# A change to a kernel

A Trainium2 kernel in raw Bass. Each change is traced through the code before it is run; then its result is given, and at the end why.

## The inputs

The reference program's inputs, by name, type and shape:

~~~text
x: float32 [8, 192, 48, 48]
L0_conv_in_proj_w: float32 [768, 192]
L0_conv_conv_w: float32 [384, 1, 3, 3]
L0_conv_conv_b: float32 [384]
L0_conv_x_proj_w: float32 [4, 44, 384]
L0_conv_dt_w: float32 [4, 384, 12]
L0_conv_dt_b: float32 [4, 384]
L0_conv_A_logs: float32 [1536, 16]
L0_conv_Ds: float32 [1536]
L0_conv_ln_w: float32 [384]
L0_conv_ln_b: float32 [384]
L0_conv_out_proj_w: float32 [192, 384]
L1_conv_w_qkv: float32 [576, 192]
L1_conv_b_qkv: float32 [576]
L1_conv_w_dw: float32 [576, 1, 3, 3]
L1_conv_b_dw: float32 [576]
L1_conv_w_proj: float32 [192, 192]
L1_conv_b_proj: float32 [192]
L1_conv_temperature: float32 [4, 1, 1]
~~~

## The kernel

This version passes the check below. Parts that the changes do not touch are left out, as marked.

~~~python
from contextlib import ExitStack
import numpy as np
import concourse.bass as bass
from concourse import mybir
F32 = mybir.dt.float32
BF16 = mybir.dt.bfloat16
ALU = mybir.AluOpType
ACT = mybir.ActivationFunctionType
ds = bass.ds
NB, C, H, W = 8, 192, 48, 48
L = H * W
CP = 96
CT = C // CP
DI = 384
J = DI // 128
K, N, R = 4, 16, 12
CH = 8 * W
NC = L // CH
HP = H + 2
PAD = HP * HP
JC = J * CH
HEADS, HD = 4, 48
PAIRS = HEADS // 2
MT = L // 128
QC = 2 * CH
QT = 6
GN_OPS = 21
LN65536 = 16.0 * float(np.log(2.0))
U = 0
DTS = U + 2 * J * L
DT0 = (64, 0, 96, 32)
ROWS = 4
ROWB = DTS + L
ROWC = ROWB + 2 * ROWS * CH
Y = ROWC + 2 * ROWS * CH
XS = Y + J * L
NH = 4
DEL, DU, DBU, HB = (XS + i * JC for i in (0, 2, 4, 8))
SCAN_END = HB + NH * JC
# ... lines 40 to 57 stand in the diff
Z = J * L
SQ = 0
XN0 = Y + J * L
PADS = PAD + 4
V = 0
XP2 = V + PAIRS * L
XN1 = XP2 + 3 * PADS
AREA = SCAN_END + 2 * JC
X = AREA - CT * L
VT = X - MT * PAIRS * 128
KZ = VT - PAIRS * L
Q = KZ - PAIRS * L
PB = Q - 4 * QC
XPAD = J * L
XF = XPAD + PADS + 8
WCUR = XF + CT * L
KS = XN1 + CT * L
SUMS = KS + 10 * MT
assert SUMS + 128 <= PB
assert XN0 + CT * L <= X and XN1 + CT * L <= Q and WCUR + CT * 128 <= PB and STG + 2 * L <= XS
assert XF >= XPAD + L and XPAD == XP2 + L
def build(nc, t, out):
    ctx = ExitStack()
    with ctx:
        def sb(name, shape, dt=F32):
            return ctx.enter_context(nc.sbuf_tensor(name, shape, dt))
        def sem(name):
            return ctx.enter_context(nc.semaphore(name))
        w_in = sb("w_in", [CP, CT, 2 * DI])
        w_xp = sb("w_xp", [128, J, 2, 128])
        w_dt = sb("w_dt", [128, K, DI])
        ident = sb("ident", [128, 128])
        a_neg = sb("a_neg", [128, J, K, N])
        d_skip = sb("d_skip", [128, J, K])
        d_sum = sb("d_sum", [128, J, 2])
        d_diag = sb("d_diag", [128, J, 128])
        w_cv = sb("w_cv", [128, J, 9])
        b_cv = sb("b_cv", [128, J])
        b_dt = sb("b_dt", [128, J, K])
        ln_w = sb("ln_w", [128, J])
        ln_b = sb("ln_b", [128, J])
        w_out = sb("w_out", [128, J, C])
        gmat = sb("gmat", [CP, CP])
        mean_m = sb("mean_m", [128, 128])
        w_qkv = sb("w_qkv", [CP, CT, QT * 128])
        b_qkv = sb("b_qkv", [128, QT])
        w_dw = sb("w_dw", [128, QT, 9])
# ... lines 105 to 172 left out
        stored = sem("stored")
# ... lines 174 to 185 left out
        xp_dv = sem("xp_dv")
# ... lines 187 to 191 left out
        scan = sem("scan")
        dbus = sem("dbus")
        carry = sem("carry")
        hcs = sem("hcs")
# ... lines 196 to 202 left out
        yev = sem("yev")
        dp_mm = sem("dp_mm")
        dp_rd = sem("dp_rd")
        dp_a = sem("dp_a")
        dp_v = sem("dp_v")
# ... lines 208 to 211 left out
        cen = sem("cen")
# ... lines 213 to 216 left out
        nrm = sem("nrm")
        gate = sem("gate")
        o_mm = sem("o_mm")
        x1s = sem("x1s")
# ... lines 221 to 241 left out
        x2s = sem("x2s")
# ... lines 243 to 258 left out
        def wait_stored(e, b):
            e.wait_ge(stored, b * 16 + 16)
# ... lines 261 to 264 left out
        def snap(e, v):
            return v if isinstance(v, int) else e.snap(v)
        def conv_taps(e, base, i, done, src, dst, w, bias):
            base = snap(e, base + 18 * i)
# ... lines 269 to 284 left out
        def copy_vt(e, b, p, g):
            n = (min(4 * g + 4, MT) - 4 * g) * 128
            e.wait_ge(vt_mm, b * 10 + (5 * p + g + 1))
            e.activation(vt[:, p, 4 * g:min(4 * g + 4, MT)],
                         ps[:, 3 + g % 2, 0:n].rearrange("p (m c) -> p m c", c=128), ACT.Copy).then_inc(vt_ev, 1)
# ... lines 290 to 293 left out
        def walk(e, body):
            for k in range(K):
                last, nxt = ((k - 1, NC - 1) if k else None), ((k + 1, 0) if k < K - 1 else None)
                body(k, 0, 0, last, (k, 1))
                with e.Fori(0, 2) as cc:
                    c = e.snap(2 * cc)
                    body(k, c + 1, 1, (k, c), (k, c + 2))
                    body(k, c + 2, 0, (k, c + 1), (k, c + 3))
                body(k, NC - 1, 1, (k, NC - 2), nxt)
        def pos(k, c):
            return c * CH if k < 2 else (NC - 1) * CH - c * CH
# ... lines 305 to 313 left out
        def y_chunk(k, c):
            if k % 2 == 0:
                return y_v[:, :, ds(pos(k, c), CH)]
            return y_v.rearrange("p j (h w) -> p j w h", h=H)[:, :, ds(c * 8 if k < 2 else (NC - 1) * 8 - c * 8, 8), :]
        def y_psum(k):
            p = ps[:, 5:8, 0:CH]
            return p if k % 2 == 0 else p.rearrange("p j (w h) -> p j w h", w=8)
        @block.sync
        def _(e):
# ... lines 323 to 333 left out
            def c_group(g, k, c, q):
                before = ROWS * ((q + 2) % 4) + ROWS
                e.wait_ge(hcp, g * NP + (NP * (q // 2) + sum(n < before for n in POOL_N)))
                alone(e)
                e.wait_ge(c_ps, g * ND + (ND * (q // 2) + sum(n < before for n in DVE_N)))
                row_group(g, k, c, q, N, row_c, c_in)
            def scan_rows(b):
                for o in range(2):
                    e.wait_ge(xp_dv, b * 12 + (6 * o + 8))
# ... lines 343 to 348 left out
                b_group(e.snap(b * 24), 0, 0, 0)
                def body(k, c, par, last, nxt):
                    g = e.snap(b * 24 + (c + k * NC))
                    for q in range(4):
                        if q < 3:
                            b_group(g, k, c, q + 1)
                        elif nxt:
                            if nxt[0] != k and nxt[0] == 1:
                                e.wait_ge(rows_out[1], b * 16 + 16)
                                alone(e)
                            b_group(g + 1, *nxt, 0)
                        c_group(g, k, c, q)
                walk(e, body)
            def image(b, nxt):
# ... lines 363 to 366 left out
                e.dma_start(xf, t["x"][ds(nxt, 1)].rearrange("o (t p) l -> p (o t) l", p=CP)).then_inc(x_in, 16)
                e.wait_ge(x2s, b * 12 + 16)
                e.dma_start(out[ds(b, 1)].rearrange("o (t p) l -> p (o t) l", p=CP), x_v).then_inc(stored, 16)
# ... lines 370 to 373 left out
            e.wait_ge(stored, (NB + 1) * 16)
        @block.tensor
        def _(e):
# ... lines 377 to 394 left out
                if j:
                    e.wait_ge(in_ev, 3 * j)
                in_proj_tile(j)
            def front(b):
                for o in range(2):
                    e.wait_ge(gel if o == 0 else uwh, b * 3 + 3)
                    alone(e)
                    with e.Fori(0, 3) as cc:
                        for s in range(2):
                            e.wait_ge(xp_ev, b * 12 + cc * 2 + (6 * o + s + 1))
                            e.wait_ge(xp_dv, b * 12 + cc * 2 + (6 * o + s + 1))
                            for j in range(J):
                                m = e.matmul(ps[:, 2 * o + s, 0:CH], w_xp[:, j, o],
                                             u_v[:, o, j, ds(cc * 2 * CH + s * CH, CH)], start=j == 0, stop=j == J - 1)
                            m.then_inc(xp_mm, 1)
            def scan_phase(b):
                def delta_tile(k, c, j, bank=0):
                    e.matmul(ps[:, bank, 0:CH], w_dt[:, k, j * 128:(j + 1) * 128], dts[:, ds(pos(k, c), CH)],
                             start=True, stop=True).then_inc(dp_mm, 1)
                for j in range(J):
                    delta_tile(0, 0, j, 2 + j)
                for q in range(GM):
                    n, bank = ct_group(q)
                    for i in range(n):
                        o, t = divmod(8 * q + i, MT)
                        m = e.matmul(ps[:, bank, 64 * i:64 * i + 64], stage[:, o, t * 128:(t + 1) * 128],
                                     ident[0:4 * N, 0:4 * N], is_transpose=True)
                    m.then_inc(ct_mm, 1)
                e.wait_ge(ct_cp, b * GM + GM)
                def turn(g, m):
                    n, at, tt = turn_at(m)
                    if tt == 0:
                        e.wait_ge(scan, g * 48 + (3 + 3 * n + 3))
                    e.wait_ge(turn_cp, g * NT + (NT + at))
                    for j in range(J):
                        i = e.matmul(ps[:, 0, j * 128:(j + 1) * 128], hb[:, n % NH, j, tt * 128:(tt + 1) * 128],
                                     ident[:], is_transpose=True)
                    i.then_inc(turn_mm, 1)
                def turned_sum(g, m):
                    n, at, tt = turn_at(m)
                    e.wait_ge(turn_cp, g * NT + (NT + at + 1))
                    for j in range(J):
                        i = e.matmul(ps[:, 5 + j, tt * 128:(tt + 1) * 128], ht[:, tt, j * 128:(j + 1) * 128], ident[:],
                                     start=False, stop=False)
                    i.then_inc(turn_sum, 1)
                def state_sum(g, i):
                    if i in POOL_N:
# ... lines 442 to 450 stand in the diff
                    for i in SUM_ORDER:
                        if SUM_AT[i] == m and i in POOL_N:
                            state_sum(g, i)
                    if turn_at(m):
                        turn(g, m)
                    if turn_at(m - 1):
                        turned_sum(g, m - 1)
                    for i in SUM_ORDER:
                        if SUM_AT[i] == m and i in DVE_N:
# ... lines 460 to 480 stand in the diff
                                e.matmul(ps[:, 5 + j, 0:CH], d_diag[:, j], u_v[:, 0, j, ds(pos(k, c), CH)],
                                         start=False, stop=False)
                            else:
                                e.matmul(y_psum(k)[:, j], ident[:], y_chunk(k, c)[:, j], start=False, stop=False)
                walk(e, body)
                g = e.snap(b * 24 + 23)
                slot(g, N)
                slot(g, N + 1)
            def back(b):
                alone(e)
                with e.Fori(0, 3) as cc:
                    for s in range(2):
                        e.wait_ge(cen, b * 6 + cc * 2 + (s + 1))
                        for j in range(J):
                            m = e.matmul(ps[:, 6 + s, 0:CH], mean_m[:], y_v[:, j, ds(cc * 2 * CH + s * CH, CH)],
                                         start=j == 0, stop=j == J - 1)
                        m.then_inc(mu_mm, 1)
                with e.Fori(0, 3) as cc:
                    for s in range(2):
                        e.wait_ge(sqs, b * 6 + cc * 2 + (s + 1))
                        e.wait_ge(nrm, b * 18 + cc * 6 + (3 * s + 3))
                        for j in range(J):
                            m = e.matmul(ps[:, s, 0:CH], mean_m[:], sq_v[:, j, ds(cc * 2 * CH + s * CH, CH)],
                                         start=j == 0, stop=j == J - 1)
                        m.then_inc(var_mm, 1)
                e.wait_ge(xnz, b * 2 + 2)
                e.wait_ge(cen, b * 6 + 8)
                alone(e)
                with e.Fori(0, 3) as cc:
                    for s in range(2):
                        for j in range(J):
                            e.wait_ge(z_ge, b * 18 + cc * 6 + (3 * s + j + 1))
                            for k in range(CT):
                                m = e.matmul(ps[:, 2 + 3 * s + j, 0:CH], w_in[:, k, DI + j * 128:DI + (j + 1) * 128],
                                             xn0[:, k, ds(cc * 2 * CH + s * CH, CH)], start=k == 0, stop=k == CT - 1)
                            m.then_inc(z_mm, 1)
                e.wait_ge(z_ge, b * 18 + 24)
                alone(e)
                with e.Fori(0, 3) as cc:
                    for s in range(2):
                        e.wait_ge(gate, b * 18 + cc * 6 + (3 * s + 3))
                        for h in range(CT):
                            e.wait_ge(x1s, b * 12 + cc * 4 + (2 * s + h + 1))
                            for j in range(J):
                                m = e.matmul(ps[0:CP, 2 * s + h, 0:CH], w_out[:, j, h * CP:(h + 1) * CP],
                                             y_v[:, j, ds(cc * 2 * CH + s * CH, CH)], start=j == 0, stop=j == J - 1)
                            m.then_inc(o_mm, 1)
            def attention(b):
# ... lines 529 to 565 left out
                for p in range(PAIRS):
                    if p == 0:
# ... lines 568 to 573 left out
                        for c in range(NC):
# ... lines 575 to 579 left out
                    else:
                        e.wait_ge(ex, (b * 6 + 3) * 36 + 3)
                        group_sum(b + 1, 0, 0)
                        for c in range(NC):
# ... lines 584 to 604 left out
                    for c in range(3):
                        turn = e.snap(b * 6 + (c + 3 * p))
                        base = e.snap(turn * 36)
# ... lines 608 to 625 left out
                                             pb[:, w % 4, s * CH:(s + 1) * CH], start=m == 0, stop=m == MT - 1)
                            i.then_inc(pv, 1)
                        if p == 1:
                            e.wait_ge(ex, base + 3)
                            in_proj_tile(b * 3 + c + 3)
                        scores(0)
                        for m in range(MT):
                            if m + 1 < MT:
                                scores(m + 1)
                            values(2 * m)
                            values(2 * m + 1)
                e.wait_ge(o_ev, b * 6 + 7)
                row_sum(1, 0)
                row_sum(1, 1)
                for c in range(NC):
                    if c + 2 < NC:
                        row_sum(1, c + 2)
                    e.wait_ge(on, b * 12 + (6 + c + 1))
                    for h in range(CT):
                        e.wait_ge(x2s, b * 12 + (2 * c + h + 1))
                        for p in range(PAIRS):
                            m = e.matmul(ps[0:CP, 4 + 2 * (c % 2) + h, 0:CH], w_pr[:, p, h * CP:(h + 1) * CP],
                                         q_v[:, p, c * CH:(c + 1) * CH], start=p == 0, stop=p == PAIRS - 1)
                        m.then_inc(p_mm, 1)
            with e.Fori(0, NB) as b:
                for i, f in enumerate((front, scan_phase, back, attention)):
                    if i == 1:
                        wait_stored(e, b)
                        alone(e)
                    f(b)
                    barrier(e, b, i)
        @block.vector
        def _(e):
            e.memset(ones[:], 1.0).then_inc(prepared, 1)
            e.memset(eps5[:], 1e-5).then_inc(prepared, 1)
            e.memset(ntiny[:], -1e-24).then_inc(prepared, 1)
            e.memset(stiny[:], 65536e-24).then_inc(prepared, 1)
            e.memset(ln_shift[:], 0.5 * LN65536).then_inc(prepared, 1)
            e.wait_ge(consts, 16 * len(loads))
            e.memset(zeros[:], 0.0).then_inc(prepared, 1)
            e.scalar_tensor_tensor(out=t_neg[:], in0=t_all[:], scalar=-1.0, in1=t_all[:],
                                   op0=ALU.mult, op1=ALU.min).then_inc(prepared, 1)
            e.tensor_tensor(d_sum[:], d_skip[:, :, 0:2], d_skip[:, :, 2:4], ALU.add).then_inc(prepared, 1)
            e.wait_ge(prepared, 8)
            e.tensor_tensor(d_sum[:, :, 0], d_sum[:, :, 0], d_sum[:, :, 1], ALU.add).then_inc(prepared, 1)
            e.wait_ge(prepared, 9)
            for j in range(J):
# ... lines 673 to 679 stand in the diff
            def channel_stats(x):
                for k in range(CT):
                    for i in range(6):
                        e.bn_stats(gst[:, k, i], x[:, k, i * CH:(i + 1) * CH]).then_inc(gn_v, 1)
            def groupnorm(b, q, x, xn):
                g = snap(e, (b * 2 + q) * GN_OPS)
                e.wait_ge(gn_v, g + 12)
                alone(e)
                for k in range(CT):
                    e.bn_aggr(gmv[:, k], gst[:, k].rearrange("p a c -> p (a c)")).then_inc(gn_v, 1)
                e.wait_ge(gn_v, g + 14)
                e.wait_ge(gn_p, b * 4 + (2 * q + 1))
                e.tensor_tensor(gdm[:], gmv[:, :, 0], ps[0:CP, 5, 0:CT], ALU.subtract).then_inc(gn_v, 1)
                e.tensor_copy(gmean[:], ps[0:CP, 5, 0:CT]).then_inc(gn_v, 1)
                e.wait_ge(gn_v, g + 16)
                e.tensor_tensor(gd2[:], gdm[:], gdm[:], ALU.mult).then_inc(gn_v, 1)
                e.wait_ge(gn_v, g + 17)
                e.tensor_tensor(gq[:], gd2[:], gmv[:, :, 1], ALU.add).then_inc(gn_v, 1)
                e.wait_ge(gn_a, b * 4 + (2 * q + 2))
                e.scalar_tensor_tensor(out=gnb[:, q], in0=gmean[:], scalar=-1.0, in1=grs[:, q],
                                       op0=ALU.mult, op1=ALU.mult).then_inc(gn_v, 1)
                e.wait_ge(gn_v, g + 19)
                for k in range(CT):
                    e.tensor_scalar(xn[:, k], x[:, k], grs[:, q, k:k + 1], gnb[:, q, k:k + 1],
                                    ALU.mult, ALU.add).then_inc(gn_v, 1)
            def conv_tiles(b):
                e.wait_ge(pad0, b + 1)
                for j in range(J):
                    e.wait_ge(in_ev, b * 9 + (3 * j + 3))
                    conv_taps(e, b * 54, j, conv, xpad, u_v[:, 0, j], w_cv, b_cv)
            e.wait_ge(x_in, 16)
            channel_stats(xf)
            groupnorm(0, 0, xf, xf)
            conv_tiles(0)
            def front(b):
                o, u = column_copy(e, b, 0)
                e.tensor_copy(o, u).then_inc(uwh, 1)
                for o in range(2):
                    alone(e)
                    with e.Fori(0, 3) as cc:
                        for s in range(2):
                            m = e.snap(b * 12 + cc * 2 + (6 * o + s))
                            e.wait_ge(xp_mm, m + 1)
                            e.tensor_copy(stage[:, o, ds(cc * 2 * CH + s * CH, CH)],
                                          ps[0:4 * N, 2 * o + s, 0:CH]).then_inc(xp_dv, 1)
            def scan_phase(b):
                def delta(g, par, j, bank=1):
                    e.wait_ge(dp_a, g * 9 + SOFT_N["ln", j])
                    e.scalar_tensor_tensor(out=dlt[:, par, j], in0=dlt[:, par, j], scalar=0.0, in1=ps[:, bank, 0:CH],
                                           op0=ALU.max, op1=ALU.add).then_inc(dp_v, 1)
                for q in range(GM):
                    n, bank = ct_group(q)
                    e.wait_ge(ct_mm, b * GM + (q + 1))
                    for a in range(2):
                        m = e.tensor_copy(c_t[:, 8 * q:8 * q + n, N * a:N * a + N],
                                          ps[:, bank, 0:64 * n].rearrange("p (t r) -> p t r", r=4 * N)
                                          [:, :, 2 * N * a + N:2 * N * a + 2 * N])
                    m.then_inc(ct_cp, 1)
                for j in range(J):
                    delta(e.snap(b * 24), 0, j, 2 + j)
                def body(k, c, par, last, nxt):
                    g = e.snap(b * 24 + (c + k * NC))
                    g16, g48, gd = e.snap(g * 16), e.snap(g * 48), e.snap(g * ND)
                    for i in range(N):
# ... lines 744 to 746 left out
                        if free in TURN_N:
                            e.wait_ge(turn_mm, g * NT + ((NT, 0)[before] + 3 * TURN_N.index(free) + 3))
                        else:
                            e.wait_ge(ysum, g * NS + ((NS, 0)[before] + SUM_ORDER.index(free) + 1))
                        for j in range(J):
                            e.wait_ge(da, g48 + (3 * i + j + 1))
                            e.tensor_tensor_scan(rev(hb[:, i % NH, j], k), rev(ps[:, 2 + j, 0:CH], k),
                                                 rev(dbu[:, i % NH, j], k), hst[:, i, j:j + 1],
                                                 ALU.mult, ALU.add).then_inc(scan, 1)
                        if i == 0 and last:
# ... lines 757 to 759 left out
                        if nxt and i in LN_AT:
                            delta(g + 1, 1 - par, LN_AT[i])
                def times_c(g, i):
                    if i not in DVE_N:
                        return
                    d = DVE_N.index(i)
                    e.wait_ge(scan, g * 48 + (3 + 3 * i + 3))
                    e.wait_ge(c_ps, g * ND + (ND + d + 1))
                    e.wait_ge(carry, g * 16 + (N + i + 1))
                    e.tensor_tensor(hb[:, i % NH], hb[:, i % NH], ps[:, 1:2, 0:CH].broadcast_to([128, J, CH]),
                                    ALU.mult).then_inc(hcs, 1)
                walk(e, body)
                times_c(e.snap(b * 24 + 23), N - 1)
            def back(b):
                alone(e)
                with e.Fori(0, 3) as cc:
                    for s in range(2):
                        o = y_v[:, :, ds(cc * 2 * CH + s * CH, CH)]
                        e.wait_ge(mu_mm, b * 6 + cc * 2 + (s + 1))
                        e.tensor_tensor(o, o, ps[:, 6 + s:7 + s, 0:CH].broadcast_to([128, J, CH]),
                                        ALU.subtract).then_inc(cen, 1)
                e.wait_ge(cen, b * 6 + 8)
                alone(e)
                with e.Fori(0, 3) as cc:
                    for s in range(2):
                        e.wait_ge(rsd, b * 12 + cc * 4 + (2 * s + 2))
                        for j in range(J):
                            o = y_v[:, j, ds(cc * 2 * CH + s * CH, CH)]
                            e.scalar_tensor_tensor(out=o, in0=o, scalar=ln_w[:, j:j + 1], in1=ps[:, s, 0:CH],
                                                   op0=ALU.mult, op1=ALU.mult).then_inc(nrm, 1)
                e.wait_ge(nrm, b * 18 + 24)
# ... lines 791 to 801 left out
                with e.Fori(0, 3) as cc:
                    for s in range(2):
                        for h in range(CT):
                            xo = x_v[:, h, ds(cc * 2 * CH + s * CH, CH)]
                            e.wait_ge(o_mm, b * 12 + cc * 4 + (2 * s + h + 1))
                            e.tensor_tensor(xo, xo, ps[0:CP, 2 * s + h, 0:CH], ALU.add).then_inc(x1s, 1)
                        for h in range(CT):
                            e.wait_ge(x1s, b * 12 + cc * 4 + (2 * s + h + 5))
                            e.bn_stats(gst[:, h, ds(cc * 2 + s, 1)].rearrange("p a c -> p (a c)"),
                                       x_v[:, h, ds(cc * 2 * CH + s * CH, CH)]).then_inc(gn_v, 1)
            def attention(b):
# ... lines 813 to 823 left out
                def newton_k(p):
                    n = e.snap(b * 8 + 4 * p)
# ... lines 826 to 851 left out
                for c in range(NC):
# ... lines 853 to 859 left out
                for c in range(NC):
                    if c in (1, 2):
                        divide(1, c + 3)
                    for h in range(CT):
                        xo = x_v[:, h, c * CH:(c + 1) * CH]
                        e.wait_ge(p_mm, b * 12 + (2 * c + h + 1))
                        e.scalar_tensor_tensor(out=xo, in0=ps[0:CP, 4 + 2 * (c % 2) + h, 0:CH], scalar=b_pr[:, h:h + 1],
                                               in1=xo, op0=ALU.add, op1=ALU.add).then_inc(x2s, 1)
# ... lines 868 to 875 left out
        def _(e):
            e.wait_ge(consts, 16 * len(loads))
            e.activation(a_neg[:], a_neg[:], ACT.Exp).then_inc(exp_a, 1)
            for s, v in ((z_ge, 6), (qk_ev, 2), (ex, 3), (o_ev, 1), (xp_ev, 2), (c_ps, ND)):
                e.sem_inc(s, v)
            e.wait_ge(prepared, 13)
            def group_std(b, q):
                e.wait_ge(gn_p, b * 4 + (2 * q + 2))
                e.activation(glog[:], ps[0:CP, 5, 8:8 + CT], ACT.Ln, bias=eps5[0:CP]).then_inc(gn_a, 1)
                e.wait_ge(gn_a, b * 4 + (2 * q + 1))
                e.activation(grs[:, q], glog[:], ACT.Exp, scale=-0.5).then_inc(gn_a, 1)
            def pad_tile(n):
                for q in range(3):
                    e.wait_ge(in_mm, n * 3 + (q + 1))
                    e.activation(xpad[:, 16 * q + 1:16 * q + 17, 1:1 + W].rearrange("p (a h) w -> p a h w", a=2),
                                 ps[:, 2 * q:2 * q + 2, 0:CH].rearrange("p a (h w) -> p a h w", w=W),
                                 ACT.Copy).then_inc(in_ev, 1)
            e.preload_act_table_set("natural_log_exp_and_others")
            group_std(0, 0)
            for j in range(J):
                if j:
                    wait_conv(e, 0, j - 1)
                pad_tile(j)
            def front(b):
                alone(e)
                e.preload_act_table_set("gelu_and_others")
                for j in range(J):
                    wait_conv(e, b, j)
                    e.activation(u_v[:, 0, j], u_v[:, 0, j], ACT.Gelu).then_inc(gel, 1)
                o, u = column_copy(e, b, 2)
                e.activation(o, u, ACT.Copy).then_inc(uwh, 1)
                for o in range(2):
                    with e.Fori(0, 3) as cc:
                        for s in range(2):
                            q = 2 * o + s
                            at = cc * 2 * CH + s * CH
                            e.wait_ge(xp_mm, b * 12 + cc * 2 + (6 * o + s + 1))
                            e.activation(dts[64 - 64 * o:128 - 64 * o, ds(at, CH)], ps[64:128, q, 0:CH],
                                         ACT.Copy).then_inc(xp_ev, 1)
            def scan_phase(b):
                def softplus(g, par, k, op, j, bank=1):
                    x, y = dlt[:, par, j], du[:, par, j]
                    if op == "x":
                        e.wait_ge(dp_mm, g * 3 + (j + 1))
                        e.activation(x, ps[:, bank, 0:CH], ACT.Identity, bias=b_dt[:, j, k:k + 1]).then_inc(dp_rd, 1)
                    elif op == "abs":
                        e.wait_ge(dp_rd, g * 3 + (j + 1))
                        e.activation(y, x, ACT.Abs).then_inc(dp_a, 1)
                    elif op == "exp":
                        e.wait_ge(dp_a, g * 9 + SOFT_N["abs", j])
# ... lines 926 to 937 stand in the diff
                    e.activation(hst[:, i], src, ACT.Copy).then_inc(carry, 1)
                def c_copy(g, i, nxt):
# ... lines 940 to 948 stand in the diff
                    e.wait_ge(hcs, g * ND + (d + 1))
                    e.activation(ps[:, 1, 0:CH], row_c[:, q % 2, i % ROWS], ACT.Copy).then_inc(c_ps, 1)
                def turned_product(g, k, c, m):
                    n, at, tt = turn_at(m)
                    t = c * 3 if k < 2 else (NC - 1) * 3 - c * 3
                    e.wait_ge(turn_mm, g * NT + (NT + at + 1))
# ... lines 955 to 964 stand in the diff
                e.wait_ge(ct_cp, b * GM + GM)
                for j in range(J):
                    softplus(g0, 0, 0, "x", j, 2 + j)
                for i, op, j in SOFT:
                    softplus(g0, 0, 0, op, j, 2 + j)
                for o in range(2):
                    e.wait_ge(rows_out[o], b * 16 + 16)
                def body(k, c, par, last, nxt):
                    g = e.snap(b * 24 + (c + k * NC))
                    g16, g48 = e.snap(g * 16), e.snap(g * 48)
                    e.wait_ge(dp_v, g * 3 + 3)
                    for i in range(N):
                        if nxt and i == 3:
                            e.wait_ge(dbus, g16 + 8)
                        for j in range(J):
                            e.wait_ge(scan, g48 + (3 * i + j + 1))
                            e.activation(ps[:, 2 + j, 0:CH], dlt[:, par, j], ACT.Exp,
# ... lines 982 to 987 stand in the diff
                                turned_product(g, k, c, i - 1)
                        if i == 0 and last:
                            hold_state(*last, N - 1)
                            c_copy(g - 1, N - 1, None)
                        if i >= 1:
                            hold_state(k, c, i - 1)
                        if nxt and i in LN_AT:
                            softplus(g + 1, 1 - par, nxt[0], "ln", LN_AT[i])
# ... lines 996 to 1002 stand in the diff
                                    softplus(g + 1, 1 - par, nxt[0], op, j)
                walk(e, body)
                e.wait_ge(scan, b * 1152 + (1152 + 3))
                hold_state(K - 1, NC - 1, N - 1)
                g = e.snap(b * 24 + 23)
# ... lines 1008 to 1014 stand in the diff
                        e.wait_ge(cen, b * 6 + cc * 2 + (s + 3))
                        e.activation(sq_v[:, :, ds(cc * 2 * CH + s * CH, CH)], y_v[:, :, ds(cc * 2 * CH + s * CH, CH)],
                                     ACT.Square).then_inc(sqs, 1)
                with e.Fori(0, 3) as cc:
                    for s in range(2):
                        e.wait_ge(var_mm, b * 6 + cc * 2 + (s + 1))
                        e.activation(ps[:, s, 0:CH], ps[:, s, 0:CH], ACT.Ln, bias=eps5[:]).then_inc(rsd, 1)
                        e.wait_ge(rsd, b * 12 + cc * 4 + (2 * s + 1))
                        e.activation(ps[:, s, 0:CH], ps[:, s, 0:CH], ACT.Exp, scale=-0.5).then_inc(rsd, 1)
                e.preload_act_table_set("gelu_and_others")
                with e.Fori(0, 3) as cc:
                    for s in range(2):
                        for j in range(J):
                            e.wait_ge(z_mm, b * 18 + cc * 6 + (3 * s + j + 1))
                            e.activation(z_v[:, j, ds(cc * 2 * CH + s * CH, CH)], ps[:, 2 + 3 * s + j, 0:CH],
                                         ACT.Gelu).then_inc(z_ge, 1)
                e.preload_act_table_set("natural_log_exp_and_others")
            def attention(b):
                group_std(b, 1)
                def pad_qkv(i):
                    if i >= 3:
                        wait_cv2(e, b, i - 3)
                    alone(e)
                    with e.Fori(0, 3) as cc:
                        for s in range(2):
                            e.wait_ge(qk_mm, b * 36 + cc * 2 + (6 * i + s + 1))
                            e.activation(xp2[i % 3][:, ds(cc * 16 + (8 * s + 1), 8), 1:1 + W],
                                         ps[:, 6 + s, 0:CH].rearrange("p (h w) -> p h w", w=W),
                                         ACT.Identity, bias=b_qkv[:, i:i + 1]).then_inc(qk_ev, 1)
                def root(x, y, z, w, done, n):
                    e.activation(y, x, ACT.Relu, bias=ntiny[:]).then_inc(done, 1)
                    e.wait_ge(done, n + 1)
                    e.activation(z, y, ACT.Ln, scale=65536.0, bias=stiny[:]).then_inc(done, 1)
                    e.wait_ge(done, n + 2)
                    e.activation(w, z, ACT.Exp, scale=-0.5, bias=ln_shift[:]).then_inc(done, 1)
                def q_norm(p, c):
                    e.wait_ge(n_mm, b * 14 + (7 * p + c + 1))
                    s = ps[:, c % 2, 0:CH]
                    root(s, s, s, sqq[p][:, c * CH:(c + 1) * CH], n_ac,
                         b * 36 + (18 * p + 3 * c))
                def invert_sums(p, c):
                    s = ps[:, 6 - 4 * p + c % 2, 0:CH]
                    n = b * 24 + (12 * p + 2 * c)
                    e.wait_ge(r_mm, b * 12 + (6 * p + c + 1))
                    e.activation(s, s, ACT.Ln).then_inc(r_ac, 1)
                    e.wait_ge(r_ac, n + 1)
                    e.activation(s, s, ACT.Exp, scale=-1.0).then_inc(r_ac, 1)
# ... lines 1062 to 1064 left out
                for p in range(PAIRS):
                    if p == 0:
# ... lines 1067 to 1073 left out
                        for c in range(NC):
# ... lines 1075 to 1078 left out
                    else:
                        for c in range(NC):
# ... lines 1081 to 1094 left out
                    with e.Fori(0, 3) as c:
                        turn = e.snap(b * 6 + c + 3 * p)
                        base = e.snap(turn * 36)
# ... lines 1098 to 1108 left out
                        e.activation(q_v[:, p, ds(c * QC, QC)].rearrange("p (s l) -> p s l", s=2),
                                     ps[:, 6:8, 0:CH], ACT.Copy).then_inc(o_ev, 1)
                for c in range(NC):
# ... lines 1112 to 1120 left out
        def _(e):
# ... lines 1122 to 1131 left out
                e.tensor_tensor(w_cur, w_in[:, :, j * 128:(j + 1) * 128],
                                ones[0:CP, 0:1, None].broadcast_to([CP, CT, 128]), ALU.mult).then_inc(w_st, 1)
            def next_conv(b):
                alone(e)
                clear_border(xpad).then_inc(pad0, 1)
                for j in range(1, J):
                    e.wait_ge(in_ev, b * 9 + 3 * j)
                    stage_weights(j)
            stage_weights(0)
            next_conv(0)
            def front(b):
                o, u = column_copy(e, b, 1)
                e.tensor_tensor(o, u, ones[:, 0:1, None].broadcast_to([128, W, H]), ALU.mult).then_inc(uwh, 1)
            def scan_phase(b):
                def delta_u(g, par, k, c):
                    e.wait_ge(dp_v, g * 3 + 3)
                    e.tensor_tensor(du[:, par], dlt[:, par], u_v[:, k % 2, :, ds(pos(k, c), CH)], ALU.mult)\
                        .then_inc(dp_u, 1)
                g0 = e.snap(b * 24)
                delta_u(g0, 0, 0, 0)
                e.wait_ge(dp_u, g0 + 1)
                def delta_u_b(g, i, par):
                    q = i // ROWS
                    e.wait_ge(b_in[q % 2], g * 32 + (16 * (q // 2) + 16))
                    e.tensor_tensor(dbu[:, i % NH], du[:, par],
                                    row_b[:, q % 2, i % ROWS:i % ROWS + 1].broadcast_to([128, J, CH]),
                                    ALU.mult).then_inc(dbus, 1)
                def times_c(g, i):
                    q = i // ROWS
                    e.wait_ge(c_in[q % 2], g * 32 + (16 * (q // 2) + 16))
                    e.wait_ge(scan, g * 48 + (3 + 3 * i + 3))
                    e.wait_ge(carry, g * 16 + (N + i + 1))
                    e.tensor_tensor(hb[:, i % NH], hb[:, i % NH],
                                    row_c[:, q % 2, i % ROWS:i % ROWS + 1].broadcast_to([128, J, CH]),
                                    ALU.mult).then_inc(hcp, 1)
                for i in range(3):
                    delta_u_b(g0, i, 0)
                def body(k, c, par, last, nxt):
                    g = e.snap(b * 24 + (c + k * NC))
                    for i in range(N):
                        if i < N - 3 or nxt:
                            if i == N - 3:
                                e.wait_ge(dp_u, g + 2)
                            e.wait_ge(scan, g * 48 + (3 * i + 3))
                            if i < N - 3:
                                delta_u_b(g, i + 3, par)
                            else:
# ... lines 1179 to 1185 stand in the diff
                e.wait_ge(x_in, b * 32 + 32)
                alone(e)
                for k in range(CT):
                    e.tensor_scalar(xn0[:, k], x_v[:, k], grs[:, 0, k:k + 1], gnb[:, 0, k:k + 1],
                                    ALU.mult, ALU.add).then_inc(xnz, 1)
            def attention(b):
                alone(e)
                for v in xp2:
                    m = clear_border(v)
                m.then_inc(kclr, 1)
                e.tensor_tensor(sum_rows.rearrange("p (h c) -> p h c", h=2), ssel[:, :, None].broadcast_to([128, 2, 64]),
                                ones[:, 0:1, None].broadcast_to([128, 2, 64]), ALU.mult).then_inc(sums_in, 1)
                e.wait_ge(kclr, b + 1)
                wait_cv2(e, b, QT - 1)
                alone(e)
                stage_weights(0)
                e.wait_ge(n_mm, b * 14 + 14)
                e.wait_ge(vt_mm, b * 10 + 10)
                next_conv(b + 1)
            with e.Fori(0, NB) as b:
                for i, f in enumerate((front, scan_phase, back, attention)):
                    if i == 1:
                        wait_stored(e, b)
                        alone(e)
                    f(b)
                    barrier(e, b, i)
    return nc
def layouts(i):
    f = np.float32
    def col(a):
        return np.ascontiguousarray(np.moveaxis(a.reshape(J, 128, *a.shape[1:]), 0, 1))
    def heads(a, fill=0.0):
        o = np.full((QT * 128,) + a.shape[1:], fill, f)
        for s in range(3):
            for h in range(HEADS):
                at = ((h // 2) * 3 + (1, 2, 0)[s]) * 128 + 64 * (h % 2)
                o[at:at + HD] = a[s * C + h * HD:s * C + (h + 1) * HD]
        return o
    xp = i["L0_conv_x_proj_w"]
    w_xp = np.zeros((2, 128, DI), f)
    w_dt = np.zeros((K, 128, DI), f)
    for k in range(K):
        a = k // 2
        w_xp[k % 2, 32 * a:32 * a + 2 * N] = xp[k, R:]
        w_xp[k % 2, 64 + 32 * a:64 + 32 * a + R] = xp[k, :R]
        w_dt[k, DT0[k]:DT0[k] + R] = i["L0_conv_dt_w"][k].T
    b_dw = heads(i["L1_conv_b_dw"])
# ... lines 1233 to 1247 left out
    return {
# ... lines 1249 to 1252 left out
        "a_logs": np.transpose(i["L0_conv_A_logs"].reshape(K, J, 128, N), (2, 1, 0, 3)),
        "ds": np.transpose(i["L0_conv_Ds"].reshape(K, J, 128), (2, 1, 0)),
# ... lines 1255 to 1279 left out
~~~

## The check

Each version is built for the chip and then run in the instruction-level simulator with its race detector on. The run must end, and the outputs must be finite and agree with the reference within bounds. A version can fail by a data race, a semaphore race, a deadlock, NaN or inf, wrong values, a read of memory that it has not written, or a refusal by the build. The simulator fills memory that was never written with NaN and refuses most reads of bytes that still belong to an earlier tile.

## Change 1, to the kernel above

~~~diff
--- before.py
+++ after.py
@@ -40,18 +40,18 @@
 STG = Y
 HT = SCAN_END
 CT_T = HT + JC
-POOL_N = (0, 3, 8, 12)
+POOL_N = (0, 3, 6, 9)
 TURN_N = (1, 4, 7, 10, 13)
 DVE_N = tuple(i for i in range(N) if i not in POOL_N + TURN_N)
 NP, ND, NT = len(POOL_N), len(DVE_N), 3 * len(TURN_N)
-SUM_AT = {0: 3, 2: 4, 3: 6, 5: 7, 6: 8, 8: 11, 9: 12, 11: 13, 12: 15, 14: 16, 15: 17}
+SUM_AT = {0: 3, 2: 4, 3: 6, 5: 7, 6: 9, 8: 10, 9: 12, 11: 13, 12: 14, 14: 16, 15: 17}
 SUM_ORDER = tuple(sorted(SUM_AT, key=SUM_AT.get))
 NS = len(SUM_ORDER)
-ADD_AT = {5: 0, 9: 1, 14: 2}
-DELTA_AT = {1: 0, 2: 1, 4: 2}
-X_AT = {2: 0, 3: 1, 5: 2}
-SOFT = ((3, "abs", 0), (4, "exp", 0), (4, "abs", 1), (5, "ln", 0), (6, "exp", 1), (6, "abs", 2), (7, "exp", 2),
-        (8, "ln", 1), (9, "ln", 2))
+ADD_AT = {5: 0, 8: 1, 11: 2}
+DELTA_AT = {1: 0, 4: 1, 7: 2}
+X_AT = {2: 0, 5: 1, 8: 2}
+SOFT = ((3, "abs", 0), (4, "exp", 0), (5, "ln", 0), (6, "abs", 1), (7, "exp", 1), (8, "ln", 1),
+        (9, "abs", 2), (10, "exp", 2), (11, "ln", 2))
 SOFT_N = {(op, j): n + 1 for n, (i, op, j) in enumerate(SOFT)}
 LN_AT = {i: j for i, op, j in SOFT if op == "ln"}
 GM = 5
@@ -442,9 +442,9 @@
                         e.wait_ge(hcp, g * NP + (NP + POOL_N.index(i) + 1))
                     else:
                         e.wait_ge(hcs, g * ND + (1 + DVE_N.index(i) + 1))
-                    if i == 0:
-                        e.wait_ge(yev, g + 1)
                     for j in range(J):
+                        if i == 0:
+                            e.wait_ge(yev, g * 3 + (j + 1))
                         m = e.matmul(ps[:, 5 + j, 0:CH], ident[:], hb[:, i % NH, j], start=i == 0, stop=i == N - 1)
                     m.then_inc(ysum, 1)
                 def slot(g, m):
@@ -460,21 +460,15 @@
                             state_sum(g, i)
                 def body(k, c, par, last, nxt):
                     g = e.snap(b * 24 + (c + k * NC))
-                    g3, gd = e.snap(g * 3), e.snap(g * ND)
+                    gd = e.snap(g * ND)
                     for m in range(N):
                         j = DELTA_AT.get(m) if nxt else None
-                        if j == 0:
-                            e.wait_ge(hcs, gd + 1)
-                            delta_tile(*nxt, 0, 1)
+                        if j is not None:
+                            e.wait_ge(hcs, gd + (1, 2, 3)[j])
+                            delta_tile(*nxt, j, 1)
                         if m < 2 and last:
                             slot(g - 1, N + m)
                         slot(g, m)
-                        if j == 1:
-                            e.wait_ge(dp_rd, g3 + (3 + 1))
-                            delta_tile(*nxt, 1, 1)
-                        if j == 2:
-                            e.wait_ge(hcs, gd + (1 + DVE_N.index(2) + 1))
-                            delta_tile(*nxt, 2, 1)
                         if m in ADD_AT:
                             j = ADD_AT[m]
                             if k == 0:
@@ -673,7 +667,7 @@
                 e.tensor_scalar(d_diag[:, j], ident[:], d_sum[:, j, 0:1], None, ALU.mult).then_inc(prepared, 1)
             e.wait_ge(exp_a, 1)
             e.tensor_scalar(a_neg[:], a_neg[:], -1.0, None, ALU.mult).then_inc(prepared, 1)
-            for s, v in ((xp_dv, 2), (scan, 3), (hcs, 1), (yev, 1), (cen, 2), (x1s, 4), (x2s, 4), (nrm, 6), (stored, 16),
+            for s, v in ((xp_dv, 2), (scan, 3), (hcs, 1), (yev, 3), (cen, 2), (x1s, 4), (x2s, 4), (nrm, 6), (stored, 16),
                          (turn_mm, NT), (turn_cp, NT), (turn_sum, NT)):
                 e.sem_inc(s, v)
             e.wait_ge(prepared, 13)
@@ -926,12 +920,10 @@
                         e.activation(y, y, ACT.Exp, scale=-1.0).then_inc(dp_a, 1)
                     else:
                         e.wait_ge(dp_a, g * 9 + SOFT_N["exp", j])
-                        if bank == 1 and j == 0:
-                            e.wait_ge(dp_rd, g * 3 + 3)
-                        if bank == 1 and j == 1:
-                            e.wait_ge(hcs, g * ND + (1 + DVE_N.index(6) + 1 - ND))
+                        if bank == 1 and j < 2:
+                            e.wait_ge(dp_rd, g * 3 + (j + 2))
                         if bank == 1 and j == 2:
-                            e.wait_ge(dp_v, g * 3 + 2)
+                            e.wait_ge(hcs, g * ND + (1 + DVE_N.index(8) + 1 - ND))
                         e.activation(ps[:, bank, 0:CH], y, ACT.Ln, bias=1.0).then_inc(dp_a, 1)
                 def hold_state(k, c, i):
                     src = zeros[:] if isinstance(c, int) and c == NC - 1 else hb[:, i % NH, :, CH - 1 if k < 2 else 0]
@@ -940,9 +932,9 @@
                     if i not in DVE_N:
                         return
                     if nxt and i == 2:
-                        e.wait_ge(dp_rd, g * 3 + (3 + 2))
-                    if nxt and i in (5, 9):
-                        e.wait_ge(dp_v, g * 3 + (3 + (1 if i == 5 else 3)))
+                        e.wait_ge(dp_rd, g * 3 + (3 + 1))
+                    if nxt and i in (5, 8, 11):
+                        e.wait_ge(dp_v, g * 3 + (3 + (i - 2) // 3))
                     d = DVE_N.index(i)
                     q = i // ROWS
                     e.wait_ge(c_in[q % 2], g * 32 + (16 * (q // 2) + 16))
@@ -955,10 +947,10 @@
                     e.wait_ge(turn_sum, g * NT + (NT + at - 2))
                     e.activation(ht[:, tt], ps[:, 0, 0:CH], ACT.Copy,
                                  scale=c_t[:, ds(t + (k % 2 * MT + tt), 1), k // 2 * N + n]).then_inc(turn_cp, 1)
-                def store_y(g, k, c):
+                def store_y(g, k, c, j):
                     e.wait_ge(ysum, g * NS + 2 * NS)
                     e.wait_ge(turn_sum, g * NT + 2 * NT)
-                    e.activation(y_chunk(k, c), y_psum(k), ACT.Copy).then_inc(yev, 1)
+                    e.activation(y_chunk(k, c)[:, j], y_psum(k)[:, j], ACT.Copy).then_inc(yev, 1)
                 alone(e)
                 e.preload_act_table_set("natural_log_exp_and_others")
                 g0 = e.snap(b * 24)
@@ -982,6 +974,8 @@
                                          scale=a_neg[:, j, k, i:i + 1]).then_inc(da, 1)
                             if nxt and j == 0 and i in X_AT:
                                 softplus(g + 1, 1 - par, nxt[0], "x", X_AT[i])
+                            if j < 2 and i == 3 and last:
+                                store_y(g - 1, *last, j + 1)
                             if j == 1 and i < 2 and last:
                                 turned_product(g - 1, *last, N - 1 + i)
                             elif j == 1 and turn_at(i - 1):
@@ -996,7 +990,7 @@
                         if i >= 1:
                             c_copy(g, i - 1, nxt)
                         if i == 2 and last:
-                            store_y(g - 1, *last)
+                            store_y(g - 1, *last, 0)
                         if nxt:
                             for at, op, j in SOFT:
                                 if at == i and op != "ln":
@@ -1008,7 +1002,8 @@
                 c_copy(g, N - 1, None)
                 turned_product(g, K - 1, NC - 1, N - 1)
                 turned_product(g, K - 1, NC - 1, N)
-                store_y(g, K - 1, NC - 1)
+                for j in range(J):
+                    store_y(g, K - 1, NC - 1, j)
             def back(b):
                 with e.Fori(0, 3) as cc:
                     for s in range(2):
@@ -1179,7 +1174,7 @@
                                 delta_u_b(g + 1, i + 3 - N, 1 - par)
                         if i in POOL_N:
                             times_c(g, i)
-                        if nxt and i == 10:
+                        if nxt and i == 12:
                             delta_u(g + 1, 1 - par, *nxt)
                 walk(e, body)
             def back(b):
~~~

### Trace

1. The hunks in order.
   - Constants: `POOL_N` (0,3,6,9), `SUM_AT`, `ADD_AT`, `DELTA_AT`, `X_AT` and `SOFT` change. These set which engine multiplies each state, at which PE steps the sums and adds are issued, and when PSUM bank 1 is used.
   - PE `state_sum`: the `yev` wait moves into the j loop, at `g * 3 + (j + 1)`.
   - PE `body`: delta tiles 0, 1, 2 are issued before the slots at m = 1, 4, 7, on `hcs`. `g3` is dropped.
   - Vector preamble: `yev` seed goes from 1 to 3.
   - ACT `softplus`: the waits before the bank 1 `Ln` change (`dp_rd`, `hcs`).
   - ACT `c_copy`: `dp_rd` and `dp_v` waits change.
   - `store_y` takes j and stores one bank (5+j). It is called at i = 2 for j = 0, at i = 3 for j = 1, 2, and three times at the tail.
   - Pool: `delta_u` of the next chunk moves from i = 10 to i = 12.

2. Counts. The new `DVE_N` is (2,5,8,11,12,14,15), so ND = 7, NP = 4 and NT = 15, as before. `SUM_AT` has keys 0,2,3,5,6,8,9,11,12,14,15, so every non-turned state is summed once and NS = 11 stays. All its slots differ, so `SUM_ORDER` is exactly the order in which PE increments `ysum`. `g3` was used only by the removed lines.

3. Does `yev` count correctly? The seed is 3, and each chunk adds 3. For chunk g the wait 3g+j+1 is met once store j of chunk g-1 is done (3 + 3(g-1) + j+1). At g = 0 the values 1, 2, 3 are met by the seed; at g = 24 they are 73, 74, 75, and 3+72 = 75 closes it. All increments after the seed come from ACT, whose queue the Trainium skill calls strict FIFO, in j order. PE writes bank 5 with `start` while ACT may still read bank 6 or 7; these are different banks. No other `yev` line is printed.

4. Is `y_v` safe for the adds? For k >= 1, `y_chunk(k, c)[:, j]` is read at m = 5, 8, 11 without its own wait. PE has by then passed `state_sum(0)` in slot 3, whose last wait is 3g+3: all stores of g-1. At k = 1, c = 0 the column view needs the rows stored by (0, 5), and that wait covers them. The next `store_y` waits for the full `ysum`, after the adds in PE order. Slices `[:, j]` of both views have equal shapes: 384 elements, or w by h for odd k.

5. Bank 1 over one middle chunk, g to g+1.
   - PE tile 0 at m = 1 waits `hcs` 7g+1: all products of g-1 read.
   - ACT x0 at i = 2. `c_copy(2)` at i = 3 waits `dp_rd` 3g+4, which is x0.
   - PE tile 1 at m = 4 waits `hcs` 7g+2: product 2 is done (seed 1 + 7g + 1).
   - ACT x1 at i = 5, j = 0. Then ln0 in the same i waits `dp_rd` 3(g+1)+2 = x1.
   - `c_copy(5)` at i = 6 waits `dp_v` 3g+4: the Vector `delta` 0 has read ln0.
   - PE tile 2 at m = 7 waits 7g+3: product 5 done. x2 at i = 8, then ln1 waits `dp_rd` 3(g+1)+3 = x2.
   - `c_copy(8)` waits `dp_v` 3g+5: `delta` 1 done.
   - ln2 at i = 11 waits 7(g+1)+1+2+1-7 = 7g+4: product 8 done. `c_copy(11)` waits `dp_v` 3g+6.

   Each new user of bank 1 therefore follows the last reader. Copies 12, 14 and 15 wait on `hcs` 7g+d+1, that is, on the preceding product.

6. Is the `dp_a` order right? `SOFT` has one entry for each i from 3 to 11, in the order abs0, exp0, ln0, abs1, and so on, so list number equals issue number. abs1 at i = 6 follows x1 at 5, and abs2 at 9 follows x2 at 8. `LN_AT` is {5:0, 8:1, 11:2} for both ACT and Vector, so `dp_v` also goes in j order. The prologue runs all three x first and uses banks 2+j, so the conditional waits are skipped there.

7. Does Pool's move to i = 12 starve anything? `delta_u` waits `dp_v` 3(g+1)+3, made by Vector at i = 11. At i = 12 Pool has already waited for scan 12, later than that. The first reader is at i = 13, behind `e.wait_ge(dp_u, g + 2)`. `du` is overwritten only after ln2 has read it, through `dp_a` then `dp_v`.

8. Could `hb` reuse (four slots) deadlock? Scan i needs the sum or last turn of state i-4.
   - Scan 4 needs slot 3, which now waits for stores at ACT i = 3; those follow exponentials needing only scan 2, and `ysum` of g-1, complete after PE m = 1.
   - Scan 7 needs sum 3 in slot 6: after slot 5, which needs scan 4 and earlier ACT work.
   - Scan 10 needs sum 6 in slot 9. Pool's product 6 needs scan 6 and `carry` 6, held at ACT i = 7. Pool sums precede the turn in a slot.
   - Scan 12 needs sum 8 in slot 10, fed by the product after `c_copy(8)` at ACT i = 9.
   - Scan 13 needs sum 9 in slot 12; product 9 needs `carry` 9 at ACT i = 10. Slot 11's turn needs scan 10 and the turned product at ACT i = 11.
   - Scan 15 needs sum 11 in slot 13. The next chunk's scan 0 needs sum 12 in slot 14, whose copy needs product 11.

   The exact place of Vector `times_c` is in left-out lines. The tail `times_c(..., N - 1)` after `walk` fits one step's lag: product i at step i+1. With that, `delta` 0, 1, 2 at Vector steps 5, 8, 11 precede products 5, 8, 11, as bank 1 needs. ln2 at ACT i = 11 waits for product 8 from Vector step 9, so no cycle appears.

9. Row buffers. `c_group` derives its counts from `POOL_N` and `DVE_N`. For q = 0, `before` = 12 gives 4 and 4 (old 3 and 5); q = 2 gives NP+2 and ND+1; q = 3 gives NP+3 and ND+2. Pool takes 0,3,6,9 ascending, so the counts name the right rows. Group 3 (rows 12 to 15) is requested after `b_group(g+1, 0)`; the wait of `b_group` is left out, and its contents do not depend on the changed sets in any printed line. Pool reads row 9 behind `c_in` for q = 2.

10. First and last chunks. With `last` None at the first chunk no store is issued, and the seed serves. With `nxt` None no delta tile, softplus or `delta_u` is issued, and the guarded `c_copy` waits vanish with them. The tail stores j = 0, 1, 2 after both remaining turned products. PE's tail issues slots 16 and 17; slot 17 puts `turned_sum(16)` before sum 15, which has `stop`.

11. Operands. A Vector product still has one PSUM input, Pool still touches SBUF only, and `store_y` reads one fp32 bank. SBUF sizes do not change. The extra dynamic slices are small, though their register cost cannot be counted here.

12. Weighing. No certain or likely fault was found. The riskiest new access is ln2 writing bank 1 at i = 11; `e.wait_ge(hcs, g * ND + (1 + DVE_N.index(8) + 1 - ND))` closes it, being exactly product 8. The split store is closed by the per-bank `yev` values with seed 3. The remaining risk lies in left-out lines on the placement of Vector products and in `yev` users. The forecast is a pass.

Verdict before the run: it passes the check (chance of passing: 83 in 100).

### Result

The version passed the check. It also gave the right result on a Trainium2 chip.

## Why change 1 passed

A near version deadlocked:

~~~text
DeadlockException: Deadlock detected!
simulate(): machine quiescent with 10 timeline(s) still parked — deadlock:
  Core 0: PE waits for ACT, ACT waits for PE.
  The program has branches, so an instruction said to be still to come may never run.
  Core 0: PE is stuck at I-2974 (Matmult, kernel.py:448): yev (Sem139) is 1 and must be >= 2. ACT I-18831 (Activation, kernel.py:953) would add 1, but comes 191 instructions after I-18414, where ACT is stuck; 47 more instructions would add to it.
[cut]
~~~

From that version to this one:

~~~diff
--- before.py
+++ after.py
@@ -668,5 +668,5 @@
             e.wait_ge(exp_a, 1)
             e.tensor_scalar(a_neg[:], a_neg[:], -1.0, None, ALU.mult).then_inc(prepared, 1)
-            for s, v in ((xp_dv, 2), (scan, 3), (hcs, 1), (yev, 1), (cen, 2), (x1s, 4), (x2s, 4), (nrm, 6), (stored, 16),
+            for s, v in ((xp_dv, 2), (scan, 3), (hcs, 1), (yev, 3), (cen, 2), (x1s, 4), (x2s, 4), (nrm, 6), (stored, 16),
                          (turn_mm, NT), (turn_cp, NT), (turn_sum, NT)):
                 e.sem_inc(s, v)
~~~

The easiest place to break was the split of `store_y` into three stores. One chunk now adds 3 to `yev`, and `state_sum(g, 0)` waits before each of banks 5, 6 and 7 with `e.wait_ge(yev, g * 3 + (j + 1))`. In the first chunk (g = 0) no store has run, so the values 1, 2 and 3 must come from the preamble. `(yev, 3)` supplies exactly these. For later g, the seed plus 3g stores gives 3g + 3, so the wait for j is met only once store j of chunk g-1 is done.

The near version differs in that seed alone: `(yev, 1)`. Its message has PE at I-2974 with `yev` 1 where 2 is needed: j = 0 passed, j = 1 did not. The next increment, ACT I-18831, stands 191 instructions after I-18414, where ACT is stuck waiting for PE.

The awaited semaphore is not named. Likely it is `turn_mm`: a Pool sum precedes the turn in its slot, so slot 3's turn is never issued, while ACT needs it in `turned_product` at i = 4, well before the first store in the next chunk. The rule comes from the code and the message: a seed must cover every wait that precedes the first real increment. The simulator and the chip run both gave the right result.

The trace in hindsight. Step 3 decided it: seed 3, waits 1, 2, 3 at g = 0, and 75 at g = 24 recount correctly, and the near version's message confirms that seed as vital.

Step 7 is false in "At i = 12 Pool has already waited for scan 12, later than that". With `scan` seeded at 3, Pool's wait g * 48 + 3 * 12 + 3 means scans 0 to 11; scan 12 would need 3 more. Vector's third `delta` is issued after scan 11, so that wait does not cover it. The explicit `dp_v` wait at 3(g+1)+3 does, so the finding stands.

Step 8 rested on left-out lines for where Vector multiplies, and on the unprinted `turn_at`; step 9 on the left-out wait in `b_group`. The pass settles these for the simulator, the chip result for that run.

To carry over. When one signalled store is split into several and the waits are rescaled, recompute the semaphore's initial value too: check that it meets every wait of the first trip that comes before any real increment.
